# A change to a kernel

A Trainium2 kernel in raw Bass. Each change is traced through the code before it is run; then its result is given, and at the end why.

## The inputs

From the reference program:

~~~python
kernel_name = 'mk_flamingo_gated_d2_seqx_r8_54fc59'
~~~

The reference program's inputs, by name, type and shape:

~~~text
x: float32 [8, 128, 256]
fside_S2_0: float32 [128]
ctx_2048: float32 [8, 128, 256]
mask_Bx1x2048_fk1: float32 [8, 1, 256]
g_xattn: float32 [2]
g_ffn: float32 [2]
L0_xattn_k: float32 [16, 256]
L0_ffn_kernel: float32 [256, 256]
L0_ffn_bias: float32 [256]
L1_xattn_Wq: float32 [128, 128]
L1_xattn_bq: float32 [128]
L1_xattn_Wk: float32 [128, 128]
L1_xattn_bk: float32 [128]
L1_xattn_Wv: float32 [128, 128]
L1_xattn_bv: float32 [128]
L1_ffn_gate_w: float32 [8, 256]
L1_ffn_w_gate: float32 [8, 256, 176]
L1_ffn_w_up: float32 [8, 256, 176]
L1_ffn_w_down: float32 [8, 176, 256]
L1_ffn_sw_gate: float32 [256, 704]
L1_ffn_sw_up: float32 [256, 704]
L1_ffn_sw_down: float32 [704, 256]
L1_ffn_shared_gate_w: float32 [256, 1]
~~~

## The kernel

This version passes the check below. Parts that the changes do not touch are left out, as marked.

~~~python
import concourse.bass as bass
from concourse import mybir
from contextlib import ExitStack
B, TOK, L = 8, 128, 256
NH0, HD0 = 16, 8
NH1, HD1 = 16, 8
NE, EI, SI = 8, 176, 704
NI = NE * EI + SI
NCH = -(-NI // 128)
WCOLS = 2 * 128 + 2 * 128 + L + 128
NEG = 1000000.0
QMAX = 127.0
ROUND = 12582912.0
EPS = 1e-05
NU = 2 * B
HU = NH1 // 2
def flamingo_program(nc, x, ctx, ctxT, mask, maskT, kpad, skip, gains, kern, biasq, wqkvT, bqk, bv,
                     routerT, wpack, ident_d, heads_d, earlier_d, out):
    f32, f32r, bf16 = mybir.dt.float32, mybir.dt.float32r, mybir.dt.bfloat16
    ALU, ACT, AX = mybir.AluOpType, mybir.ActivationFunctionType, mybir.AxisListType
    ds = bass.ds
    stack = ExitStack()
    with stack:
        def sb(name, shape, dt=f32):
            return stack.enter_context(nc.sbuf_tensor(name, shape, dt))
        def sem(name):
            return stack.enter_context(nc.semaphore(name))
        X = sb("X", [128, B, L])
        C = sb("C", [128, B, L])
        XN = sb("XN", [128, B, L])
        CT = sb("CT", [128, 2, B, TOK])
        VT = sb("VT", [128, 2, B, TOK])
        OT = sb("OT", [128, 2, B, TOK])
        CG = sb("CG", [128, B, L])
        T = sb("T", [128, 4, L])
        KVP = sb("KVP", [128, 4, 1024])
        ident = sb("ident", [128, 128])
# ... lines 38 to 57 left out
        MB = sb("MB", [128, B, L])
        msk = sb("msk", [B, L])
        HI = sb("HI", [128, B, L], f32r)
        LO = sb("LO", [128, B, L], f32r)
        VA = sb("VA", [128, 2 * B, NH1, 16])
        VR = sb("VR", [128, 2, 2, NH1, 16])
        QS = [sb(f"QS{j}", [128, HU, L], f32r) for j in range(4)]
        KS = [sb(f"KS{j}", [128, HU, L], f32r) for j in range(4)]
        negm = sb("negm", [128, 2, HU, 2])
        mT = sb("mT", [16, 2, 2, 128], f32r)
        osb = sb("osb", [128, 2, 4, L])
        rden = sb("rden", [128, 2, L])
        def row(t):
            return t.rearrange("p h l -> p (h l)")
# ... lines 72 to 75 left out
        nd = T[:, :, :].rearrange("p (r s) l -> p r s l", r=2)
        qb = T[:, :, :].rearrange("p j l -> p (j l)").bitcast(bf16).rearrange("p (b l) -> p b l", b=B)
        qbT = VR[:, :, :, :, :].rearrange("p r k h c -> p (r k h c)").bitcast(bf16).rearrange("p (k b t) -> p k b t", k=2, b=B)
        CR = VA[:, 0:B, :, :].rearrange("p b h c -> p (b h c)").rearrange("p (k b t) -> p k b t", k=2, b=B)
        KF = OT[:, :, :, :].rearrange("p k b t -> p (k b t)")
        VF = VT[:, :, :, :].rearrange("p k b t -> p (k b t)")
        QF = row(CG[:, :, :])
        AQ = row(QS[3][0:B, 0:6, :]).rearrange("p (r l) -> p r l", r=6)
        AK = row(KS[3][0:B, 0:6, :]).rearrange("p (r l) -> p r l", r=6)
        EXPS = [KVP[:, 2 * r:2 * r + 2, :].rearrange("p a n -> p (a n)") for r in range(2)]
        XT = VT
        XTH = row(HI[:, :, :]).rearrange("p (k t) -> p k t", k=2)
        XTL = row(LO[:, :, :]).rearrange("p (k t) -> p k t", k=2)
        WST = [KVP[:, r, 0:WCOLS] for r in range(2)]
        SIL = [KVP[:, 2, r * 512:(r + 1) * 512] for r in range(2)]
        TU = [KVP[:, 3, r * 512:(r + 1) * 512] for r in range(2)]
        HH = [osb[:, 0, 2 * r:2 * r + 2, :].rearrange("p a l -> p (a l)") for r in range(2)]
        WHI = [row(QS[r][:, :, :])[:, 0:WCOLS] for r in range(2)]
        WLO = [row(KS[r][:, :, :])[:, 0:768] for r in range(2)]
        HHI = [row(QS[2][:, :, :])[:, r * 512:(r + 1) * 512] for r in range(2)]
        HLO = [row(KS[2][:, :, :])[:, r * 512:(r + 1) * 512] for r in range(2)]
        CBT = row(QS[3][:, :, :])[:, 0:1024]
        ZR = row(KS[3][:, :, :])[:, 0:512]
# ... lines 99 to 101 left out
        LG = sb("LG", [128, B, NE + 1])
        EX = sb("EX", [128, B, NE])
        early = sb("early", [128, NE, NE])
        rank = sb("rank", [128, B, NE])
        CB = sb("CB", [128, B, NE + 1])
        PS = stack.enter_context(nc.psum_tensor("PS", [128, 8, 512], f32))
        def banks(a, n):
            return PS[:, a:a + n, :].rearrange("p a c -> p (a c)")
        def scratch(name, shape):
            return nc.dram_tensor(name, shape, f32, kind="Internal").ap()
        q_dram = scratch("q_dram", [2, 128, B * L])
        k_dram = scratch("k_dram", [2, 128, B * L])
        aq_dram = scratch("aq_dram", [B, 6, L])
        ak_dram = scratch("ak_dram", [B, 6, L])
        m_dram = scratch("m_dram", [NU, 2, 16, 128])
        o_dram = scratch("o_dram", [B, 2, 128, L])
        names = """x_in ctx_in ctxT_in consts_in kern_in attn_in mask_in router_in
            consts_done wq_done tanh_done var_done rstd_done xn_done vt_ps vt_done vc_done g_ps cg_done
            dstep astep pstep kt_ps diag_done sk_ps kq_done kv_done y_ps yx_done ot_part ot_ps x1_done
            kp_ps k_done k_hi k_lo k_out vp_ps v_t v_done va_ones aux_done aux_out zeroed mq_done
            xq_t xq_done qT_ps qT_done f_ps x2_done q_ps q_done q_hi q_lo q_out
            s_ps s_used mx_done mt_done m_out e_ps p_done pv_done o_sb o_out
            vr_done rden_done x3_done xt_ps xt_done xth_done xtl_done l_ps l_done l_exp cb_done
            cbt_ps cbt_done cbt_zero acc_zero zr_done whi_done wlo_done w_used
            guc_g guc_u guc_c sil_done t_done h_done hhi_done hlo_done down_done y_done out_done""".split()
        S = {n: sem(n) for n in names}
        T_in = [sem(f"T_in{j}") for j in range(4)]
        st_in = [sem(f"st_in{j}") for j in range(4)]
        m_in = [sem(f"m_in{j}") for j in range(4)]
        w_in = [sem(f"w_in{j}") for j in range(2)]
        nd_in = [sem(f"nd_in{j}") for j in range(2)]
        block = stack.enter_context(nc.Block())
        def need(eng, name, n):
            if not (isinstance(n, int) and n <= 0):
                eng.wait_ge(S[name], n)
        def after(eng, ins, name, n):
            ins.then_inc(S[name], 1)
            eng.wait_ge(S[name], n)
        class Steps:
            def __init__(self, eng, name):
                self.eng, self.name, self.n = eng, name, 0
            def tick(self, ins):
                ins.then_inc(S[self.name], 1)
                self.n += 1
            def sync(self):
                self.eng.wait_ge(S[self.name], self.n)
            def link(self, ins):
                self.tick(ins)
                self.sync()
        @block.sync
        def _(sp):
# ... lines 153 to 156 left out
            def load_T(i):
                for j in range(4):
                    need(sp, "y_ps", 4 * i + j - 3)
                    sp.dma_start(T[:, j, :], shifted[ds(4 * i + j, 1), :, :].rearrange("h p l -> (h p) l")).then_inc(T_in[j], 16)
            load_T(0)
            with sp.Fori(1, NH0 // 4) as i:
                load_T(i)
            sp.wait_ge(S["aux_done"], 13)
            sp.dma_start(aq_dram, AQ.bitcast(f32)).then_inc(S["aux_out"], 16)
            sp.dma_start(ak_dram, AK.bitcast(f32)).then_inc(S["aux_out"], 16)
            sp.wait_ge(S["k_hi"], 4)
            sp.dma_start(k_dram[0], row(HI[:, :, :]).bitcast(f32)).then_inc(S["k_out"], 16)
            sp.wait_ge(S["k_lo"], 4)
            sp.dma_start(k_dram[1], row(LO[:, :, :]).bitcast(f32)).then_inc(S["k_out"], 16)
            sp.wait_ge(S["q_hi"], 4)
            sp.dma_start(q_dram[0], row(HI[:, :, :]).bitcast(f32)).then_inc(S["q_out"], 16)
            sp.wait_ge(S["q_lo"], 4)
            sp.dma_start(q_dram[1], row(LO[:, :, :]).bitcast(f32)).then_inc(S["q_out"], 16)
            sp.wait_ge(S["k_out"], 32)
            sp.wait_ge(S["q_out"], 32)
            sp.wait_ge(S["aux_out"], 32)
            sp.wait_ge(S["zeroed"], 8)
            def halves(src, b, half):
                v = src.rearrange("s (d h) n -> (s d) h n", h=NH1)
                return v[:, half * HU:(half + 1) * HU, ds(b * L, L)]
            def load_stack(i, j):
                b, half = 2 * i + j // 2, j % 2
                need(sp, "e_ps", 8 * (4 * i + j - 3))
                q, k = halves(q_dram, b, half), halves(k_dram, b, half)
                sp.dma_start(QS[j][0:16, :, :].bitcast(f32), q).then_inc(st_in[j], 16)
                sp.dma_start(QS[j][16:24, :, :].bitcast(f32), q[8:16]).then_inc(st_in[j], 16)
                sp.dma_start(QS[j][24:32, :, :].bitcast(f32), q[0:8]).then_inc(st_in[j], 16)
                sp.dma_start(KS[j][0:16, :, :].bitcast(f32), k).then_inc(st_in[j], 16)
                sp.dma_start(KS[j][16:32, :, :].bitcast(f32), k).then_inc(st_in[j], 16)
                for dst, src in ((QS, aq_dram), (KS, ak_dram)):
                    rows = src[ds(b, 1), :, :].rearrange("b r t -> (b r) t").unsqueeze(1).to_broadcast([6, HU, L])
                    sp.dma_start(dst[j][32:38, :, :].bitcast(f32), rows).then_inc(st_in[j], 16)
            def move_max(i, j):
                u = 4 * i + j
                sp.wait_ge(S["mt_done"], 2 * u + 2)
                sp.dma_start(m_dram[ds(u, 1)].rearrange("u r s t -> (u r) s t"), mT[:, j % 2, :, :].bitcast(f32)).then_inc(S["m_out"], 16)
                sp.wait_ge(S["m_out"], 16 * u + 16)
                sp.dma_start(QS[j][36:38, :, :].bitcast(f32).rearrange("p h (c t) -> p (h c) t", c=2),
                             m_dram[ds(u, 1)].rearrange("u r s t -> (u s) r t")).then_inc(m_in[j], 16)
            def store_o(b, r):
                sp.wait_ge(S["o_sb"], 4 * b + 4)
                for g in range(4):
                    for s in range(2):
                        dst = o_dram[ds(b, 1), s].rearrange("b (a c d) t -> (b c) d a t", a=4, c=4)[g]
                        sp.dma_start(dst, osb[32 * g + 8 * s:32 * g + 8 * s + 8, r, :, :]).then_inc(S["o_out"], 16)
            def load_nd(b, r):
                sp.wait_ge(S["o_out"], 128 * b + 128)
                need(sp, "x3_done", 3 * (b - 1) + 1)
                sp.dma_start(nd[:, r, :, :], o_dram[ds(b, 1)].rearrange("b s c t -> (b c) s t")).then_inc(nd_in[r], 16)
            for j in range(4):
                load_stack(0, j)
            move_max(0, 0)
            move_max(0, 1)
            def sp_unit(i, j, first, last):
                b = 2 * i + j // 2
                if j % 2 == 0 and not (first and j == 0):
                    store_o(b - 1, (j // 2 + 1) % 2)
                if not last:
                    load_stack(i + 1, j)
                if not (last and j >= 2):
                    move_max(i + (j + 2) // 4, (j + 2) % 4)
                if j % 2 == 1 and not (first and j == 1):
                    load_nd(b - 1, (j // 2 + 1) % 2)
            for j in range(4):
# ... lines 226 to 232 left out
            load_nd(B - 1, 1)
            sp.wait_ge(S["x3_done"], 3 * B + 1)
            def load_w(i, r):
                need(sp, "whi_done", 2 * i + r - 1)
                need(sp, "wlo_done", 2 * i + r - 1)
                sp.dma_start(WST[r], wpack[ds(2 * i + r, 1), :, :].rearrange("c p n -> (c p) n")).then_inc(w_in[r], 16)
# ... lines 239 to 249 left out
        def _(act):
# ... lines 251 to 278 left out
            for n in range(4):
                act.wait_ge(S["q_done"], n + 1)
                act.activation(row(HI[:, :, :])[:, n * 512:(n + 1) * 512], QF[:, n * 512:(n + 1) * 512], ACT.Copy).then_inc(S["q_hi"], 1)
            def exps(i, j, q):
                u = 4 * i + j
                for g in range(4):
                    act.wait_ge(S["e_ps"], 8 * u + 4 * q + g + 1)
                    if g == 0:
                        need(act, "pv_done", 2 * u + q - 1)
                    act.activation(EXPS[q][:, 512 * g:512 * g + 512], PS[:, 4 + g % 2, :], ACT.Exp).then_inc(S["p_done"], 1)
            def evac_o(i, j, q):
                u, grp = 4 * i + j, 2 * (j % 2) + q
                act.wait_ge(S["pv_done"], 2 * u + q + 1)
                if grp == 0:
                    need(act, "o_out", 128 * (2 * i + j // 2 - 1))
                act.activation(osb[:, j // 2, grp, :], PS[:, 6 + q, 0:L], ACT.Copy).then_inc(S["o_sb"], 1)
            def act_unit(i, j, first):
                exps(i, j, 0)
                if not (first and j == 0):
                    evac_o(i + (j - 1) // 4, (j - 1) % 4, 1)
                exps(i, j, 1)
                evac_o(i, j, 0)
# ... lines 301 to 315 left out
            def split_w(i, r):
                c = 2 * i + r
                act.wait_ge(w_in[r], 16 * i + 16)
                need(act, "down_done", 2 * (c - 1))
                act.activation(WHI[r], WST[r], ACT.Copy).then_inc(S["whi_done"], 1)
            def act_group(i, m):
                n = 4 * i + m
                act.wait_ge(S["guc_g"], n + 1)
                need(act, "t_done", n - 1)
                act.activation(SIL[m % 2], PS[:, 4 + (3 * m) % 4, :], ACT.Silu).then_inc(S["sil_done"], 1)
            def act_hi(i, m):
                n = 4 * i + m
                act.wait_ge(S["h_done"], n + 1)
                need(act, "down_done", n - 1)
                act.activation(HHI[m % 2], HH[m % 2], ACT.Copy).then_inc(S["hhi_done"], 1)
            def act_chunks(i, first=False, last=False):
                for m in range(2 if last else 4):
                    if not (last and m == 1) and m % 2 == 1:
                        split_w(i + (m + 1) // 4, ((m + 1) // 2) % 2)
                    act_group(i, m)
                    act_hi(i, m)
# ... lines 337 to 342 left out
        def _(pool):
            ps = Steps(pool, "pstep")
            def power(k):
                pool.wait_ge(S["var_done"], k)
                pool.tensor_tensor(rstd[:, :], ve[:, :], mhalf[:, :], ALU.pow).then_inc(S["rstd_done"], 1)
# ... lines 348 to 355 left out
            def products(i):
                for j in range(4):
                    h = 4 * i + j
                    need(pool, "y_ps", h - 1)
                    v = vt16[:, :, ds(h * HD0, HD0)].unsqueeze(2).to_broadcast([128, 2 * B, HD0, HD0])
                    c = cr16[:, :, ds(h * HD0, HD0)].unsqueeze(3).to_broadcast([128, 2 * B, HD0, HD0])
                    o = KVP[:, j % 2, :].rearrange("p (n j i) -> p n j i", n=2 * B, j=HD0)
                    pool.tensor_tensor(o, v, c, ALU.mult).then_inc(S["kv_done"], 1)
# ... lines 364 to 368 left out
            def a(ins):
                aux[0] += 1
                after(pool, ins, "aux_done", aux[0])
# ... lines 372 to 380 left out
            a(pool.tensor_tensor(AK[:, 1, :], mtmp[:, 1, :], AK[:, 0, :].bitcast(f32), ALU.subtract))
            a(pool.tensor_tensor(AK[:, 3, :], mtmp[:, 1, :], AK[:, 0, :].bitcast(f32), ALU.subtract))
            a(pool.memset(AK[:, 4:6, :].bitcast(f32), 1.0))
            a(pool.memset(VA[:, :, :, 8:16], 1.0))
            power(2)
            for n in range(4):
                c = slice(n * 512, (n + 1) * 512)
                pool.wait_ge(S["k_hi"], n + 1)
                pool.tensor_tensor(row(LO[:, :, :])[:, c], KF[:, c], row(HI[:, :, :])[:, c].bitcast(f32), ALU.subtract).then_inc(S["k_lo"], 1)
            pool.wait_ge(S["v_t"], 4)
            for n in range(4):
                v = VF[:, n * 512:(n + 1) * 512].rearrange("p (n h d) -> p n h d", n=4, h=NH1)
                m = smt[:, 4 * n:4 * n + 4].unsqueeze(2).unsqueeze(3).to_broadcast([128, 4, NH1, HD1])
                pool.tensor_tensor(VA[:, 4 * n:4 * n + 4, :, 0:HD1], v, m, ALU.mult).then_inc(S["v_done"], 1)
            pool.wait_ge(S["aux_out"], 32)
            for t in QS + KS:
                pool.memset(row(t[:, :, :]).bitcast(f32), 0.0).then_inc(S["zeroed"], 1)
            power(3)
            pool.wait_ge(S["k_out"], 32)
            for n in range(4):
                c = slice(n * 512, (n + 1) * 512)
                pool.wait_ge(S["q_hi"], n + 1)
                pool.tensor_tensor(row(LO[:, :, :])[:, c], QF[:, c], row(HI[:, :, :])[:, c].bitcast(f32), ALU.subtract).then_inc(S["q_lo"], 1)
            pool.wait_ge(S["tanh_done"], 1)
            after(pool, pool.tensor_scalar(row(MB[:, :, :]), row(MB[:, :, :]), tg[:, 1:2], None, ALU.mult), "x3_done", 1)
            pool.wait_ge(S["v_done"], 4)
            def copy_v(b, r):
                need(pool, "pv_done", 4 * (b - 1))
                pool.tensor_copy(VR[:, r, :, :, :].rearrange("p k h c -> p (k h c)"),
                                 VA[:, ds(2 * b, 2), :, :].rearrange("p k h c -> p (k h c)")).then_inc(S["vr_done"], 1)
            def add_attention(b, r):
                pool.wait_ge(S["rden_done"], b + 1)
                n = nd[:, r, 0, :]
                after(pool, pool.tensor_tensor(n, n, rden[:, r, :], ALU.mult), "x3_done", 3 * b + 2)
                after(pool, pool.tensor_tensor(n, n, MB[:, ds(b, 1), :].rearrange("p b l -> p (b l)"), ALU.mult), "x3_done", 3 * b + 3)
                xb = X[:, ds(b, 1), :].rearrange("p b l -> p (b l)")
                pool.tensor_tensor(xb, xb, n, ALU.add).then_inc(S["x3_done"], 1)
            copy_v(0, 0)
            copy_v(1, 1)
            def pool_pair(i):
                for r in range(2):
                    copy_v(2 * i + r, r)
                    add_attention(2 * i + r - 2, r)
# ... lines 424 to 431 left out
            def split_low(i, r):
                c = 2 * i + r
                pool.wait_ge(S["whi_done"], c + 1)
                pool.tensor_tensor(WLO[r], WST[r][:, 0:768], WHI[r][:, 0:768].bitcast(f32), ALU.subtract).then_inc(S["wlo_done"], 1)
# ... lines 436 to 442 left out
        def _(dve):
            st = Steps(dve, "dstep")
            link, tick = st.link, st.tick
            def backwards(t):
                return t.rearrange("p b (k l) -> p b k l", k=2)[:, :, :, 127::-1]
            def layer_norm(k):
                for b in range(B):
                    tick(dve.bn_stats(bst[:, b, :], X[:, b, :]))
                st.sync()
                for b in range(B):
                    tick(dve.bn_aggr(mv[:, b, :], bst[:, b, :]))
                st.sync()
                dve.tensor_scalar(ve[:, :], mv[:, :, 1], EPS, None, ALU.add).then_inc(S["var_done"], 1)
                dve.wait_ge(S["rstd_done"], k)
                for b in range(B):
                    xb = X[:, b:b + 1, :]
                    xb, o = (backwards(xb), XN[:, b:b + 1, :].rearrange("p b (k l) -> p b k l", k=2)) if k == 1 else (xb, XN[:, b:b + 1, :])
                    dve.tensor_scalar(o, xb, mv[:, b, 0:1], rstd[:, b:b + 1],
                                      ALU.subtract, ALU.mult).then_inc(S["xn_done"], 1)
            def scale_of(amax, scale, inv, zero):
                link(dve.tensor_scalar(zero, amax, 0.0, None, ALU.is_equal))
                link(dve.scalar_tensor_tensor(out=scale, in0=amax, scalar=1.0 / QMAX, in1=zero, op0=ALU.mult, op1=ALU.add))
                if inv is not None:
                    link(dve.reciprocal(inv, scale))
# ... lines 467 to 499 left out
            def gate_rows(i):
                for j in range(4):
                    h, r = 4 * i + j, j % 2
                    dve.wait_ge(S["y_ps"], h + 1)
                    need(dve, "ot_part", h - 1)
                    c = ct16[:, :, ds(h * HD0, HD0)].unsqueeze(2).to_broadcast([128, 2 * B, HD0, HD0])
                    y = banks(2 * r, 2).rearrange("p (n j i) -> p n j i", n=2 * B, j=HD0)
                    yx = KVP[:, 2 + r, :].rearrange("p (n j i) -> p n j i", n=2 * B, j=HD0)
                    after(dve, dve.tensor_tensor(yx, y, c, ALU.mult), "yx_done", h + 1)
                    dve.tensor_reduce(ot16[:, :, ds(h * HD0, HD0)], yx, AX.X, ALU.add).then_inc(S["ot_part"], 1)
# ... lines 510 to 564 left out
            st.sync()
            dve.tensor_tensor(row(X[:, :, :]), row(X[:, :, :]), QF, ALU.add).then_inc(S["x2_done"], 1)
            dve.wait_ge(S["x2_done"], 1)
            layer_norm(3)
# ... lines 569 to 571 left out
                dve.wait_ge(S["q_ps"], n + 1)
                dve.scalar_tensor_tensor(out=QF[:, c], in0=PS[:, n, :], scalar=bqk_sb[:, 0:1], in1=row(MB[:, :, :])[:, c],
                                         op0=ALU.add, op1=ALU.mult).then_inc(S["q_done"], 1)
            def maxima(i, j):
                u = 4 * i + j
                for k in range(4):
                    dve.wait_ge(S["s_ps"], 5 * u + k + 1)
                    if k == 0:
                        need(dve, "s_ps", 5 * (u - 1))
                    half, hb = k // 2, 4 * (k % 2)
                    after(dve, dve.tensor_reduce(negm[:, j % 2, hb:hb + 4, half], banks(2 * ((5 * j + k) % 2), 2).rearrange("p (h s) -> p h s", h=4),
                                                 AX.X, ALU.max, negate=True), "s_used", 4 * u + k + 1)
            def split_max(i, j):
                u = 4 * i + j
                dve.wait_ge(S["s_ps"], 5 * u + 5)
                need(dve, "m_out", 16 * (u - 1))
                src = banks(2 * ((5 * j + 4) % 2), 1)[0:16, 0:128]
                after(dve, dve.tensor_copy(mT[:, j % 2, 0, :], src), "mt_done", 2 * u + 1)
                dve.tensor_tensor(mT[:, j % 2, 1, :], src, mT[:, j % 2, 0, :].bitcast(f32), ALU.subtract).then_inc(S["mt_done"], 1)
            def reciprocal_of(i, r):
                b = 2 * i + r
                dve.wait_ge(nd_in[r], 16 * i + 16)
                dve.reciprocal(rden[:, r, :], nd[:, r, 1, :]).then_inc(S["rden_done"], 1)
            dve.wait_ge(S["q_done"], 4)
            for j in range(2):
                maxima(0, j)
                split_max(0, j)
            def dve_unit(i, j, first, last):
                if not (last and j >= 2):
                    i2, j2 = i + (j + 2) // 4, (j + 2) % 4
                    maxima(i2, j2)
                    split_max(i2, j2)
                if j % 2 == 0 and not first:
                    reciprocal_of(i - 1, j // 2)
            for j in range(4):
                dve_unit(0, j, True, False)
            with dve.Fori(1, B // 2 - 1) as i:
                for j in range(4):
# ... lines 610 to 612 left out
            reciprocal_of(B // 2 - 1, 0)
            reciprocal_of(B // 2 - 1, 1)
            dve.wait_ge(S["x3_done"], 3 * B + 1)
            dve.wait_ge(S["q_out"], 32)
            layer_norm(4)
            xt = VF.rearrange("p (k t) -> p k t", k=2)
            for n in range(4):
                c = slice((n % 2) * 512, (n % 2 + 1) * 512)
                dve.wait_ge(S["xt_done"], n + 1)
                after(dve, dve.tensor_copy(XTH[:, n // 2, c], xt[:, n // 2, c]), "xth_done", n + 1)
                dve.tensor_tensor(XTL[:, n // 2, c], xt[:, n // 2, c], XTH[:, n // 2, c].bitcast(f32), ALU.subtract).then_inc(S["xtl_done"], 1)
            dve.wait_ge(S["l_ps"], 1)
            link(dve.tensor_copy(LG[:, :, :], PS[:, 4, 0:B * (NE + 1)].rearrange("p (b e) -> p b e", b=B)))
            lg = LG[:, :, 0:NE]
            after(dve, dve.tensor_reduce(small[:, 14, :], lg, AX.X, ALU.max), "l_done", 1)
            after(dve, dve.tensor_tensor(EX[:, :, :], lg, small[:, 14, :].unsqueeze(2).to_broadcast([128, B, NE]), ALU.subtract), "l_done", 2)
# ... lines 629 to 643 left out
            dve.tensor_tensor(CB[:, :, 0:NE], EX[:, :, :], small[:, 15, :].unsqueeze(2).to_broadcast([128, B, NE]), ALU.mult).then_inc(S["cb_done"], 1)
            dve.wait_ge(S["cbt_done"], 1)
            dve.tensor_tensor(CBT[32:32 + NE + 1, :], banks(5, 2)[0:NE + 1, :], CBT[0:NE + 1, :].bitcast(f32), ALU.subtract).then_inc(S["cbt_done"], 1)
            def gate_hidden(i, m):
                n = 4 * i + m
                dve.wait_ge(S["sil_done"], n + 1)
                dve.wait_ge(S["guc_u"], n + 1)
                after(dve, dve.tensor_tensor(TU[m % 2], SIL[m % 2], PS[:, 4 + (3 * m + 1) % 4, :], ALU.mult), "t_done", n + 1)
                dve.wait_ge(S["guc_c"], n + 1)
                need(dve, "hlo_done", n - 1)
                dve.tensor_tensor(HH[m % 2], TU[m % 2], PS[:, 4 + (3 * m + 2) % 4, :], ALU.mult).then_inc(S["h_done"], 1)
                dve.wait_ge(S["hhi_done"], n + 1)
                need(dve, "down_done", n - 1)
                dve.tensor_tensor(HLO[m % 2], HH[m % 2], HHI[m % 2].bitcast(f32), ALU.subtract).then_inc(S["hlo_done"], 1)
# ... lines 658 to 669 left out
        def _(pe):
# ... lines 671 to 693 left out
            def convolve(i):
                for j in range(4):
                    h, r = 4 * i + j, j % 2
                    pe.wait_ge(T_in[j], 16 * i + 16)
                    pe.wait_ge(S["kv_done"], h + 1)
                    need(pe, "yx_done", h - 1)
                    kv = KVP[:, r, :].rearrange("p (k n) -> p k n", k=2)
                    near, far = T[:, j, 0:128], T[:, j, 128:256]
                    mm(PS[:, 2 * r, :], near, kv[:, 0, :], start=True, stop=True)
                    mm(PS[:, 2 * r + 1, :], far, kv[:, 0, :], start=True, stop=False)
                    mm(PS[:, 2 * r + 1, :], near, kv[:, 1, :], start=False, stop=True).then_inc(S["y_ps"], 1)
# ... lines 705 to 741 left out
            for n in range(4):
                pe.wait_ge(S["xn_done"], 2 * B + 2 * n + 2)
                mm(PS[:, n, :], W3[:, 0, :], row(XN[:, :, :])[:, n * 512:(n + 1) * 512], start=True, stop=True).then_inc(S["q_ps"], 1)
            def max_tile(i, j, k):
                u = 4 * i + j
                if k == 0:
                    pe.wait_ge(st_in[j], 112 * i + 112)
                need(pe, *(("s_used", 4 * u), ("mt_done", 2 * u), ("s_used", 4 * u + 1), ("s_used", 4 * u + 2))[k])
                for n in range(4):
                    h, half = 4 * (k % 2) + n, k // 2
                    last = mm(banks(2 * ((5 * j + k) % 2), 2)[:, n * L:(n + 1) * L], QS[j][:, h, half * 128:(half + 1) * 128],
                              KS[j][:, h, :], start=True, stop=True)
                last.then_inc(S["s_ps"], 1)
            def turn_max(i, j):
                u = 4 * i + j
                pe.wait_ge(S["s_used"], 4 * u + 4)
                pe.transpose(banks(2 * ((5 * j + 4) % 2), 1)[0:16, 0:128], negm[:, j % 2, :, :].rearrange("p h c -> p (h c)"),
                             ident[:, :]).then_inc(S["s_ps"], 1)
            def scores(i, j, q):
                u = 4 * i + j
                if q == 0:
                    pe.wait_ge(m_in[j], 16 * i + 16)
                for g in range(4):
                    need(pe, "p_done", 8 * u + 4 * q + g - 1)
                    for k in range(2):
                        last = mm(PS[:, 4 + g % 2, k * L:(k + 1) * L], KS[j][:, 4 * q + g, k * 128:(k + 1) * 128],
                                  QS[j][:, 4 * q + g, :], start=True, stop=True)
                    last.then_inc(S["e_ps"], 1)
            def weigh(i, j, q):
                u = 4 * i + j
                if q == 0 and j % 2 == 0:
                    pe.wait_ge(S["vr_done"], 2 * i + j // 2 + 1)
                pe.wait_ge(S["p_done"], 8 * u + 4 * q + 4)
                need(pe, "o_sb", 2 * u + q - 1)
                for k in range(2):
                    for g in range(4):
                        h = 8 * (j % 2) + 4 * q + g
                        last = mm(PS[32 * g:32 * g + 16, 6 + q, 0:L], VR[:, (j // 2) % 2, k, h, :],
                                  EXPS[q][:, 512 * g + k * L:512 * g + (k + 1) * L], start=(k == 0), stop=(k == 1))
                last.then_inc(S["pv_done"], 1)
            def pe_unit(i, j, first, last):
                more = not (last and j >= 2)
                i2, j2 = i + (j + 2) // 4, (j + 2) % 4
                if more:
                    max_tile(i2, j2, 0)
                    max_tile(i2, j2, 1)
                scores(i, j, 0)
                if more:
                    max_tile(i2, j2, 2)
                if not (first and j == 0):
                    weigh(i + (j - 1) // 4, (j - 1) % 4, 1)
                if more:
                    max_tile(i2, j2, 3)
                scores(i, j, 1)
                weigh(i, j, 0)
                if more:
                    turn_max(i2, j2)
            pe.wait_ge(S["q_done"], 4)
            for j in range(2):
                for k in range(4):
                    max_tile(0, j, k)
                turn_max(0, j)
            for j in range(4):
                pe_unit(0, j, True, False)
            with pe.Fori(1, B // 2 - 1) as i:
# ... lines 807 to 811 left out
            for n in range(4):
                k = n // 2
                for b in range(4 * (n % 2), 4 * (n % 2) + 4):
                    pe.wait_ge(S["xn_done"], 3 * B + b + 1)
                    last = pe.transpose(PS[:, n, (b % 4) * 128:(b % 4 + 1) * 128], XN[:, b, k * 128:(k + 1) * 128], ident[:, :])
                last.then_inc(S["xt_ps"], 1)
            pe.wait_ge(S["xt_done"], 4)
            pe.wait_ge(S["router_in"], 32)
# ... lines 820 to 849 left out
            def down(i, m):
                n, r, t = 4 * i + m, m // 2, m % 2
                pe.wait_ge(S["hhi_done"], n + 1)
                pe.wait_ge(S["hlo_done"], n + 1)
                for b in range(4):
                    o = PS[:, 2 * t + b // 2, (b % 2) * L:(b % 2 + 1) * L]
                    c = slice(128 * b, 128 * b + 128)
                    mm(o, HHI[m % 2][:, c], WHI[r][:, 512:768], start=False, stop=False, skip_group_check=True)
                    mm(o, HHI[m % 2][:, c], WLO[r][:, 512:768], start=False, stop=False, skip_group_check=True)
                    last = mm(o, HLO[m % 2][:, c], WHI[r][:, 512:768], start=False, stop=False, skip_group_check=True)
                last.then_inc(S["down_done"], 1)
            def pe_chunks(i):
                for m in range(4):
                    gate_up(i + (m + 1) // 4, (m + 1) % 4)
                    down(i, m)
# ... lines 865 to 871 left out
def kernel(**inputs):
# ... lines 873 to 879 left out
    def hidden(experts, shared):
        w = np.concatenate([experts.transpose(1, 0, 2).reshape(L, NE * EI), shared, np.zeros((L, pad), f)], 1)
        return w.reshape(2, 128, NCH, 128).transpose(2, 1, 0, 3).reshape(NCH, 128, 256)
# ... lines 883 to 906 left out
    args = [nc.dram_tensor(n, v.shape, mybir.dt.from_np(v.dtype), kind="ExternalInput").ap() for n, v in arrays.items()]
    out = nc.dram_tensor("out", (B, TOK, L), mybir.dt.float32, kind="ExternalOutput").ap()
# ... lines 909 to 912 left out
~~~

## The check

Each version is built for the chip and then run in the instruction-level simulator with its race detector on. The run must end, and the outputs must be finite and agree with the reference within bounds. A version can fail by a data race, a semaphore race, a deadlock, NaN or inf, wrong values, a read of memory that it has not written, or a refusal by the build. The simulator fills memory that was never written with NaN and refuses most reads of bytes that still belong to an earlier tile. The race detector takes semaphore waits and drains, with what follows from them, as order. Queue order serves between TensorE's matmuls and transposes, except in the row-tile case below; on another engine it does not order a compute instruction's write after an earlier compute instruction's read, whatever the distance. It also counts as data races, when nothing orders them, two engines on one PSUM bank and 32-partition quadrant, reads included; two matmuls from different row tiles of one tiling mode into one bank and quadrant; and two Pool instructions in which different Q7 cores both read or both write the same 16 partitions, the cores being counted from each operand's start partition. A wait on an engine's compute instruction covers its earlier compute instructions. Most reads of SBUF or PSUM bytes last written under another tensor's name are refused, padding included.

## Change 1, to the kernel above

~~~diff
--- before.py
+++ after.py
@@ -109,19 +109,18 @@
             return PS[:, a:a + n, :].rearrange("p a c -> p (a c)")
         def scratch(name, shape):
             return nc.dram_tensor(name, shape, f32, kind="Internal").ap()
-        q_dram = scratch("q_dram", [2, 128, B * L])
-        k_dram = scratch("k_dram", [2, 128, B * L])
+        q_dram = scratch("q_dram", [B, 3, 128, L])
+        k_dram = scratch("k_dram", [B, 2, 128, L])
         aq_dram = scratch("aq_dram", [B, 6, L])
         ak_dram = scratch("ak_dram", [B, 6, L])
-        m_dram = scratch("m_dram", [NU, 2, 16, 128])
-        o_dram = scratch("o_dram", [B, 2, 128, L])
+        o_dram = scratch("o_dram", [B, 128, 2, L])
         names = """x_in ctx_in ctxT_in consts_in kern_in attn_in mask_in router_in
             consts_done wq_done tanh_done var_done rstd_done xn_done vt_ps vt_done vc_done g_ps cg_done
             dstep astep pstep kt_ps diag_done sk_ps kq_done kv_done y_ps yx_done ot_part ot_ps x1_done
             kp_ps k_done k_hi k_lo k_out vp_ps v_t v_done va_ones aux_done aux_out zeroed mq_done
             xq_t xq_done qT_ps qT_done f_ps x2_done q_ps q_done q_hi q_lo q_out
-            s_ps s_used mx_done mt_done m_out e_ps p_done pv_done o_sb o_out
-            vr_done rden_done x3_done xt_ps xt_done xth_done xtl_done l_ps l_done l_exp cb_done
+            s_ps s_used mx_done mt_done e_ps p_done pv_done o_sb o_out
+            vr_done turned rden_done x3_done xt_ps xt_done xth_done xtl_done l_ps l_done l_exp cb_done
             cbt_ps cbt_done cbt_zero acc_zero zr_done whi_done wlo_done w_used
             guc_g guc_u guc_c sil_done t_done h_done hhi_done hlo_done down_done y_done out_done""".split()
         S = {n: sem(n) for n in names}
@@ -164,62 +163,58 @@
             sp.wait_ge(S["aux_done"], 13)
             sp.dma_start(aq_dram, AQ.bitcast(f32)).then_inc(S["aux_out"], 16)
             sp.dma_start(ak_dram, AK.bitcast(f32)).then_inc(S["aux_out"], 16)
+            def store_part(dst, part, src):
+                return sp.dma_start(dst[:, part].rearrange("b p t -> p b t"), src[:, :, :].bitcast(f32))
             sp.wait_ge(S["k_hi"], 4)
-            sp.dma_start(k_dram[0], row(HI[:, :, :]).bitcast(f32)).then_inc(S["k_out"], 16)
+            store_part(k_dram, 0, HI).then_inc(S["k_out"], 16)
             sp.wait_ge(S["k_lo"], 4)
-            sp.dma_start(k_dram[1], row(LO[:, :, :]).bitcast(f32)).then_inc(S["k_out"], 16)
+            store_part(k_dram, 1, LO).then_inc(S["k_out"], 16)
             sp.wait_ge(S["q_hi"], 4)
-            sp.dma_start(q_dram[0], row(HI[:, :, :]).bitcast(f32)).then_inc(S["q_out"], 16)
+            store_part(q_dram, 0, HI).then_inc(S["q_out"], 16)
+            store_part(q_dram, 2, HI).then_inc(S["q_out"], 16)
             sp.wait_ge(S["q_lo"], 4)
-            sp.dma_start(q_dram[1], row(LO[:, :, :]).bitcast(f32)).then_inc(S["q_out"], 16)
+            store_part(q_dram, 1, LO).then_inc(S["q_out"], 16)
             sp.wait_ge(S["k_out"], 32)
-            sp.wait_ge(S["q_out"], 32)
+            sp.wait_ge(S["q_out"], 48)
             sp.wait_ge(S["aux_out"], 32)
             sp.wait_ge(S["zeroed"], 8)
-            def halves(src, b, half):
-                v = src.rearrange("s (d h) n -> (s d) h n", h=NH1)
-                return v[:, half * HU:(half + 1) * HU, ds(b * L, L)]
+            def stack_rows(src, parts, b, half, n):
+                v = bass.AP(src.tensor, half * HU * L, [[128 * L, parts * (B - 1) + n], [NH1 * L, 2 * HD1], [1, HU * L]])
+                return v[ds(parts * b, n), :, :]
             def load_stack(i, j):
                 b, half = 2 * i + j // 2, j % 2
                 need(sp, "e_ps", 8 * (4 * i + j - 3))
-                q, k = halves(q_dram, b, half), halves(k_dram, b, half)
-                sp.dma_start(QS[j][0:16, :, :].bitcast(f32), q).then_inc(st_in[j], 16)
-                sp.dma_start(QS[j][16:24, :, :].bitcast(f32), q[8:16]).then_inc(st_in[j], 16)
-                sp.dma_start(QS[j][24:32, :, :].bitcast(f32), q[0:8]).then_inc(st_in[j], 16)
-                sp.dma_start(KS[j][0:16, :, :].bitcast(f32), k).then_inc(st_in[j], 16)
-                sp.dma_start(KS[j][16:32, :, :].bitcast(f32), k).then_inc(st_in[j], 16)
+                sp.dma_start(QS[j][0:32, :, :].bitcast(f32), stack_rows(q_dram, 3, b, half, 2)).then_inc(st_in[j], 16)
+                for r in range(2):
+                    sp.dma_start(KS[j][16 * r:16 * r + 16, :, :].bitcast(f32), stack_rows(k_dram, 2, b, half, 1)).then_inc(st_in[j], 16)
                 for dst, src in ((QS, aq_dram), (KS, ak_dram)):
                     rows = src[ds(b, 1), :, :].rearrange("b r t -> (b r) t").unsqueeze(1).to_broadcast([6, HU, L])
                     sp.dma_start(dst[j][32:38, :, :].bitcast(f32), rows).then_inc(st_in[j], 16)
             def move_max(i, j):
-                u = 4 * i + j
-                sp.wait_ge(S["mt_done"], 2 * u + 2)
-                sp.dma_start(m_dram[ds(u, 1)].rearrange("u r s t -> (u r) s t"), mT[:, j % 2, :, :].bitcast(f32)).then_inc(S["m_out"], 16)
-                sp.wait_ge(S["m_out"], 16 * u + 16)
-                sp.dma_start(QS[j][36:38, :, :].bitcast(f32).rearrange("p h (c t) -> p (h c) t", c=2),
-                             m_dram[ds(u, 1)].rearrange("u r s t -> (u s) r t")).then_inc(m_in[j], 16)
+                sp.wait_ge(S["mt_done"], 2 * (4 * i + j) + 2)
+                for s in range(2):
+                    sp.dma_start(QS[j][36 + s:37 + s, :, :].bitcast(f32).rearrange("p h (c t) -> p (h c) t", c=2),
+                                 mT[:, j % 2, s, :].bitcast(f32)).then_inc(m_in[j], 16)
             def store_o(b, r):
                 sp.wait_ge(S["o_sb"], 4 * b + 4)
-                for g in range(4):
-                    for s in range(2):
-                        dst = o_dram[ds(b, 1), s].rearrange("b (a c d) t -> (b c) d a t", a=4, c=4)[g]
-                        sp.dma_start(dst, osb[32 * g + 8 * s:32 * g + 8 * s + 8, r, :, :]).then_inc(S["o_out"], 16)
+                for c in range(4):
+                    dst = o_dram[ds(b, 1)].rearrange("b (a c d) s t -> (b c) (d s) a t", a=4, c=4)[c]
+                    sp.dma_start(dst, osb[32 * c:32 * c + 16, r, :, :]).then_inc(S["o_out"], 16)
             def load_nd(b, r):
-                sp.wait_ge(S["o_out"], 128 * b + 128)
+                sp.wait_ge(S["o_out"], 64 * b + 64)
                 need(sp, "x3_done", 3 * (b - 1) + 1)
-                sp.dma_start(nd[:, r, :, :], o_dram[ds(b, 1)].rearrange("b s c t -> (b c) s t")).then_inc(nd_in[r], 16)
+                sp.dma_start(nd[:, r, :, :], o_dram[ds(b, 1)].rearrange("b c s t -> (b c) s t")).then_inc(nd_in[r], 16)
             for j in range(4):
                 load_stack(0, j)
             move_max(0, 0)
-            move_max(0, 1)
             def sp_unit(i, j, first, last):
                 b = 2 * i + j // 2
+                if not (last and j == 3):
+                    move_max(i + (j + 1) // 4, (j + 1) % 4)
                 if j % 2 == 0 and not (first and j == 0):
                     store_o(b - 1, (j // 2 + 1) % 2)
                 if not last:
                     load_stack(i + 1, j)
-                if not (last and j >= 2):
-                    move_max(i + (j + 2) // 4, (j + 2) % 4)
                 if j % 2 == 1 and not (first and j == 1):
                     load_nd(b - 1, (j // 2 + 1) % 2)
             for j in range(4):
@@ -290,7 +285,7 @@
                 u, grp = 4 * i + j, 2 * (j % 2) + q
                 act.wait_ge(S["pv_done"], 2 * u + q + 1)
                 if grp == 0:
-                    need(act, "o_out", 128 * (2 * i + j // 2 - 1))
+                    need(act, "o_out", 64 * (2 * i + j // 2 - 1))
                 act.activation(osb[:, j // 2, grp, :], PS[:, 6 + q, 0:L], ACT.Copy).then_inc(S["o_sb"], 1)
             def act_unit(i, j, first):
                 exps(i, j, 0)
@@ -381,7 +376,7 @@
             a(pool.tensor_tensor(AK[:, 1, :], mtmp[:, 1, :], AK[:, 0, :].bitcast(f32), ALU.subtract))
             a(pool.tensor_tensor(AK[:, 3, :], mtmp[:, 1, :], AK[:, 0, :].bitcast(f32), ALU.subtract))
             a(pool.memset(AK[:, 4:6, :].bitcast(f32), 1.0))
-            a(pool.memset(VA[:, :, :, 8:16], 1.0))
+            a(pool.memset(VA[:, :, :, :].rearrange("p n h (d s) -> p n h d s", s=2)[:, :, :, :, 1], 1.0))
             power(2)
             for n in range(4):
                 c = slice(n * 512, (n + 1) * 512)
@@ -391,7 +386,8 @@
             for n in range(4):
                 v = VF[:, n * 512:(n + 1) * 512].rearrange("p (n h d) -> p n h d", n=4, h=NH1)
                 m = smt[:, 4 * n:4 * n + 4].unsqueeze(2).unsqueeze(3).to_broadcast([128, 4, NH1, HD1])
-                pool.tensor_tensor(VA[:, 4 * n:4 * n + 4, :, 0:HD1], v, m, ALU.mult).then_inc(S["v_done"], 1)
+                o = VA[:, 4 * n:4 * n + 4, :, :].rearrange("p n h (d s) -> p n h d s", s=2)[:, :, :, :, 0]
+                pool.tensor_tensor(o, v, m, ALU.mult).then_inc(S["v_done"], 1)
             pool.wait_ge(S["aux_out"], 32)
             for t in QS + KS:
                 pool.memset(row(t[:, :, :]).bitcast(f32), 0.0).then_inc(S["zeroed"], 1)
@@ -572,37 +568,43 @@
                 dve.wait_ge(S["q_ps"], n + 1)
                 dve.scalar_tensor_tensor(out=QF[:, c], in0=PS[:, n, :], scalar=bqk_sb[:, 0:1], in1=row(MB[:, :, :])[:, c],
                                          op0=ALU.add, op1=ALU.mult).then_inc(S["q_done"], 1)
-            def maxima(i, j):
+            def maximum(i, j, k):
                 u = 4 * i + j
-                for k in range(4):
-                    dve.wait_ge(S["s_ps"], 5 * u + k + 1)
-                    if k == 0:
-                        need(dve, "s_ps", 5 * (u - 1))
-                    half, hb = k // 2, 4 * (k % 2)
-                    after(dve, dve.tensor_reduce(negm[:, j % 2, hb:hb + 4, half], banks(2 * ((5 * j + k) % 2), 2).rearrange("p (h s) -> p h s", h=4),
-                                                 AX.X, ALU.max, negate=True), "s_used", 4 * u + k + 1)
+                dve.wait_ge(S["s_ps"], 4 * u + k + 1)
+                if k == 0:
+                    need(dve, "turned", u - 1)
+                half, hb = k // 2, 4 * (k % 2)
+                dve.tensor_reduce(negm[:, j % 2, hb:hb + 4, half], banks(2 * (k % 2), 2).rearrange("p (h s) -> p h s", h=4),
+                                  AX.X, ALU.max, negate=True).then_inc(S["s_used"], 1)
             def split_max(i, j):
                 u = 4 * i + j
-                dve.wait_ge(S["s_ps"], 5 * u + 5)
-                need(dve, "m_out", 16 * (u - 1))
-                src = banks(2 * ((5 * j + 4) % 2), 1)[0:16, 0:128]
+                dve.wait_ge(S["turned"], u + 1)
+                if not (isinstance(i, int) and i == 0 and j < 2):
+                    dve.wait_ge(m_in[(j + 2) % 4], 32 * (i + j // 2))
+                src = PS[0:16, 6 + j % 2, L:L + 128]
                 after(dve, dve.tensor_copy(mT[:, j % 2, 0, :], src), "mt_done", 2 * u + 1)
                 dve.tensor_tensor(mT[:, j % 2, 1, :], src, mT[:, j % 2, 0, :].bitcast(f32), ALU.subtract).then_inc(S["mt_done"], 1)
             def reciprocal_of(i, r):
-                b = 2 * i + r
                 dve.wait_ge(nd_in[r], 16 * i + 16)
                 dve.reciprocal(rden[:, r, :], nd[:, r, 1, :]).then_inc(S["rden_done"], 1)
             dve.wait_ge(S["q_done"], 4)
-            for j in range(2):
-                maxima(0, j)
-                split_max(0, j)
+            for k in range(4):
+                maximum(0, 0, k)
+            split_max(0, 0)
+            for k in range(4):
+                maximum(0, 1, k)
             def dve_unit(i, j, first, last):
-                if not (last and j >= 2):
-                    i2, j2 = i + (j + 2) // 4, (j + 2) % 4
-                    maxima(i2, j2)
-                    split_max(i2, j2)
+                def max_ahead(k):
+                    if not (last and j >= 2):
+                        maximum(i + (j + 2) // 4, (j + 2) % 4, k)
+                max_ahead(0)
+                if not (last and j == 3):
+                    split_max(i + (j + 1) // 4, (j + 1) % 4)
+                max_ahead(1)
+                max_ahead(2)
                 if j % 2 == 0 and not first:
                     reciprocal_of(i - 1, j // 2)
+                max_ahead(3)
             for j in range(4):
                 dve_unit(0, j, True, False)
             with dve.Fori(1, B // 2 - 1) as i:
@@ -613,7 +615,7 @@
             reciprocal_of(B // 2 - 1, 0)
             reciprocal_of(B // 2 - 1, 1)
             dve.wait_ge(S["x3_done"], 3 * B + 1)
-            dve.wait_ge(S["q_out"], 32)
+            dve.wait_ge(S["q_out"], 48)
             layer_norm(4)
             xt = VF.rearrange("p (k t) -> p k t", k=2)
             for n in range(4):
@@ -745,28 +747,27 @@
             def max_tile(i, j, k):
                 u = 4 * i + j
                 if k == 0:
-                    pe.wait_ge(st_in[j], 112 * i + 112)
-                need(pe, *(("s_used", 4 * u), ("mt_done", 2 * u), ("s_used", 4 * u + 1), ("s_used", 4 * u + 2))[k])
+                    pe.wait_ge(st_in[j], 80 * i + 80)
+                need(pe, "s_used", 4 * u + k - 1)
                 for n in range(4):
                     h, half = 4 * (k % 2) + n, k // 2
-                    last = mm(banks(2 * ((5 * j + k) % 2), 2)[:, n * L:(n + 1) * L], QS[j][:, h, half * 128:(half + 1) * 128],
+                    last = mm(banks(2 * (k % 2), 2)[:, n * L:(n + 1) * L], QS[j][:, h, half * 128:(half + 1) * 128],
                               KS[j][:, h, :], start=True, stop=True)
                 last.then_inc(S["s_ps"], 1)
             def turn_max(i, j):
                 u = 4 * i + j
                 pe.wait_ge(S["s_used"], 4 * u + 4)
-                pe.transpose(banks(2 * ((5 * j + 4) % 2), 1)[0:16, 0:128], negm[:, j % 2, :, :].rearrange("p h c -> p (h c)"),
-                             ident[:, :]).then_inc(S["s_ps"], 1)
-            def scores(i, j, q):
-                u = 4 * i + j
-                if q == 0:
-                    pe.wait_ge(m_in[j], 16 * i + 16)
-                for g in range(4):
-                    need(pe, "p_done", 8 * u + 4 * q + g - 1)
-                    for k in range(2):
-                        last = mm(PS[:, 4 + g % 2, k * L:(k + 1) * L], KS[j][:, 4 * q + g, k * 128:(k + 1) * 128],
-                                  QS[j][:, 4 * q + g, :], start=True, stop=True)
-                    last.then_inc(S["e_ps"], 1)
+                need(pe, "mt_done", 2 * (u - 1))
+                pe.transpose(PS[0:16, 6 + j % 2, L:L + 128], negm[:, j % 2, :, :].rearrange("p h c -> p (h c)"),
+                             ident[:, :]).then_inc(S["turned"], 1)
+            def score(i, j, g):
+                if g == 0:
+                    pe.wait_ge(m_in[j], 32 * i + 32)
+                need(pe, "p_done", 8 * (4 * i + j) + g - 1)
+                for k in range(2):
+                    last = mm(PS[:, 4 + g % 2, k * L:(k + 1) * L], KS[j][:, g, k * 128:(k + 1) * 128],
+                              QS[j][:, g, :], start=True, stop=True)
+                last.then_inc(S["e_ps"], 1)
             def weigh(i, j, q):
                 u = 4 * i + j
                 if q == 0 and j % 2 == 0:
@@ -780,27 +781,32 @@
                                   EXPS[q][:, 512 * g + k * L:512 * g + (k + 1) * L], start=(k == 0), stop=(k == 1))
                 last.then_inc(S["pv_done"], 1)
             def pe_unit(i, j, first, last):
-                more = not (last and j >= 2)
-                i2, j2 = i + (j + 2) // 4, (j + 2) % 4
-                if more:
-                    max_tile(i2, j2, 0)
-                    max_tile(i2, j2, 1)
-                scores(i, j, 0)
-                if more:
-                    max_tile(i2, j2, 2)
+                def max_ahead(k):
+                    if not (last and j >= 2):
+                        max_tile(i + (j + 2) // 4, (j + 2) % 4, k)
+                score(i, j, 0)
+                score(i, j, 1)
+                max_ahead(0)
+                if not (last and j == 3):
+                    turn_max(i + (j + 1) // 4, (j + 1) % 4)
+                score(i, j, 2)
                 if not (first and j == 0):
                     weigh(i + (j - 1) // 4, (j - 1) % 4, 1)
-                if more:
-                    max_tile(i2, j2, 3)
-                scores(i, j, 1)
+                score(i, j, 3)
+                max_ahead(1)
+                score(i, j, 4)
+                score(i, j, 5)
+                max_ahead(2)
+                score(i, j, 6)
                 weigh(i, j, 0)
-                if more:
-                    turn_max(i2, j2)
+                score(i, j, 7)
+                max_ahead(3)
             pe.wait_ge(S["q_done"], 4)
-            for j in range(2):
-                for k in range(4):
-                    max_tile(0, j, k)
-                turn_max(0, j)
+            for k in range(4):
+                max_tile(0, 0, k)
+            turn_max(0, 0)
+            for k in range(4):
+                max_tile(0, 1, k)
             for j in range(4):
                 pe_unit(0, j, True, False)
             with pe.Fori(1, B // 2 - 1) as i:
~~~

### Trace

1. The hunks, in order.
- Scratch: `q_dram` becomes [B,3,128,L], `k_dram` [B,2,128,L], `o_dram` [B,128,2,L]. `m_dram` and `m_out` go, and `turned` is new.
- SP stores: three q stores (`q_out` 48) and two k stores, through `store_part`.
- SP loads: `stack_rows` and `load_stack` use five DMAs, so `st_in` steps by 80.
- `move_max`: two direct SBUF to SBUF DMAs, `m_in` by 32. `store_o`: four DMAs, `o_out` by 64. In `sp_unit`, `move_max` now leads by one unit.
- ACT: the `o_out` threshold in `evac_o`.
- Pool: ones and v values interleaved in `VA`.
- DVE: `maximum` per tile on banks 0-3. `split_max` reads `PS[0:16, 6 + j % 2, L:L + 128]`. New interleave.
- PE: `max_tile` on banks 0-3, `turn_max` into bank 6 or 7, `score` per g, new interleave.

2. Does `stack_rows` fetch the right rows in bounds? For q, parts are hi, lo, hi. The first dim steps one part (128·L) with count 3·7+2 = 23. The second steps 16·L with count 16, which spans two parts. Starts 3b and 3b+1 give hi,lo then lo,hi, as the old rows 0:16, 16:24 and 24:32 did. The largest start is 22, reaching parts 22 and 23 of 24. For k the count is 15; start 14 reaches 14 and 15 of 16. Five DMAs of 16 make 80, as `pe.wait_ge(st_in[j], 80 * i + 80)` expects. The shapes [2,16,2048] and [32,8,256] hold the same element count. The passing `m_dram` moves also paired unequal shapes ([2,16,128] with [16,2,128]), so equal counts were accepted there.

3. Does the output layout agree? `VA` now alternates value and one, so a head's 16 output rows are (d s). `store_o` writes `[(d s), a, t]` for group c, and head 8·(j%2)+4q+g equals 4·a+c with a = 2·(j%2)+q, c = g. `load_nd` reads [c, s, t]. Numerator and denominator land in `nd[:, r, 0]` and `nd[:, r, 1]`. Four DMAs give 64 per block, matching `64 * b + 64`.

4. Does `negm` stay safe? `maximum` for unit v at k=0 needs `turned` ≥ v−1, so the transpose of unit v−2, which used the same slot, is done. `turn_max(v)` waits `s_used` 4v+4. `mT` slot reuse: `split_max` at i=0, j=2 waits `m_in[0]` ≥ 32; at i=1, j=0 it waits `m_in[2]` ≥ 32. Both are the full counts of unit v−2's two DMAs. The `QS` rows 36 and 37 are rewritten after `mt_done` of that unit, which follows all four of its max tiles through `s_used` and `turned`.

5. Could the interleave deadlock? In unit 0, PE runs score 0 after `m_in[0]` ≥ 32, supplied by `move_max(0, 0)`, which depends on the prologue's `split_max(0, 0)`. `max_tile` for unit 2, k=0, needs `s_used` 7, supplied by the DVE prologue's `maximum(0, 1, k)`. `turn_max(1)` needs `s_used` 8, also from the prologue. In a middle unit u, DVE waits for `max_tile(u+2, 0)` and then `turned` u+2. PE issues those in the same order. SP's `move_max(u+1)` waits for that split, and stack u+2 was issued in SP unit u−2. No cycle appears in these lines.

6. Banks 0-3: tile k uses bank pair 2·(k%2). `need(pe, "s_used", 4 * u + k - 1)` means the tile two earlier, on the same pair, has been reduced. That closes the pair.

7. Banks 6 and 7: who touches quadrant 0? `turn_max(v)` writes and `split_max(v)` reads bank 6+v%2, partitions 0:16. `weigh(v, q)` writes bank 6+q, with `PS[32 * g:32 * g + 16, 6 + q, 0:L]` at g=0 on partitions 0:16. `evac_o` reads all partitions of bank 6+q on ACT. Columns L:L+128 are disjoint from 0:L, but by the Trainium skill's PSUM page collisions go by bank × 32-partition quadrant, whatever the column.

8. Unit 0 by hand. The split of unit 0 (bank 6) ends before score(0,0) through `mt_done`, the DMA and `m_in[0]`. `turn_max(1)` goes to bank 7 and no `weigh(·,1)` follows in this unit; `weigh(0,0)` is on bank 6. At unit 1, score 0 waits `m_in[1]` ≥ 32, so the split of unit 1 is over before `weigh(0,1)` writes bank 7. Unit 0 is clean.

9. Unit 1 by hand. PE order: scores 0 and 1, `max_tile` (3,0), `turn_max(2)` into bank 6, score 2, `weigh(0,1)`, score 3, `max_tile` (3,1), scores 4 and 5, `max_tile` (3,2), score 6, `weigh(1,0)` into bank 6. DVE order: `maximum` (3,0), then `split_max(2)` reading bank 6 twice, then `maximum` (3,1).
Does any PE wait before `weigh(1,0)` cover `split_max(2)`, that is `mt_done` ≥ 6?
- `turn_max(2)`: `mt_done` ≥ 2, which is only the split of unit 0.
- `max_tile` (3,1): `s_used` ≥ 12, which is `maximum` (2,3).
- `max_tile` (3,2): `s_used` ≥ 13, which is `maximum` (3,0), and it stands before `split_max(2)` on DVE.
- `max_tile` (3,3), `s_used` ≥ 14, would cover the split, but it comes after `weigh(1,0)`.
- scores: `p_done` only, and `m_in[1]`, not `m_in[2]`.
- `weigh(1,0)`: `p_done` ≥ 12 and `o_sb` ≥ 1. ACT reaches these through `e_ps` and `pv_done`, neither of which carries the split of unit 2.
The question stays open in the code: a DVE read and a PE write share bank 6, quadrant 0, with no order.

10. Unit 2. `turn_max(3)` writes bank 7, then after score 2 comes `weigh(1,1)` into bank 7. No `mt_done` wait above `mt_done` ≥ 4 lies between, while the split of unit 3 gives 7 and 8. Here the gap is only one score. `evac_o(1,1)` on ACT waits only `pv_done` ≥ 4, so its read of bank 7 is likewise unordered with the split. The pattern repeats in every later unit with a turn ahead.

11. Could a transitive path through SP help? SP's `move_max(u+1)` does wait for the split, but `m_in[(j+1)%4]` is waited on by PE only at the next unit's score 0. `o_out` waited in `evac_o` stems from `store_o` two blocks back, `st_in` from a load issued after `move_max(u-1)` at most, and `vr_done` from Pool, which waits on older `pv_done`. None reaches it.

12. Weighing. Layout, counts and waits on DRAM, `mT`, `negm` and banks 0-3 hold. The banks shared by the transposed maxima and the attention output lack an order between `split_max` and the following `weigh` and `evac_o`. First reached is unit 1 on bank 6, then unit 2 on bank 7. The forecast is that the race detector reports a PSUM bank conflict. Values would likely be right otherwise, since the columns do not overlap.

Verdict before the run: it fails with a data race (chance of passing: 6 in 100).

### Result

The version failed with a data race.

~~~text
PsumBankConflict: PSUM bank conflict (core 0): PE WRITE(PS) and the earlier Activation READ(PS) both use PSUM bank 6, partitions 0-31, and nothing orders them: the earlier instruction is Activation instruction #39 and engine PE is only synchronized with Activation instructions through #38.
Prior Instruction I-545 : ACT Activation wait:S[pv_done]>=1 out=[dt.float32@osb_set:[[2048, 128], [1, 256]]] in=[dt.float32@PS_set+3072:[[4096, 128], [1, 256]], 0, 1, 0] func=ActivationFunctionType.Copy  update:S[o_sb]++1
Current Instruction I-2360 :  PE Matmult wait:S[mt_done]>=2 out=[dt.float32@PS_set+3328:[[4096, 16], [1, 128]]] in=[dt.float32@ident_set:[[128, 128], [1, 128]], dt.float32@negm_set:[[32, 128], [1, 16]]] start_tensor_calc=True stop_tensor_calc=True is_transpose=True tile_size=(128, 32) tile_position=(0, 0)  update:S[turned]++1
~~~

## Trying a fix

PE's `turn_max(2)`, in unit 1, writes bank 6 at columns `L:L + 128` (offset 3328 = 6·512 + 256). Activation instruction #39 is `evac_o` of unit 0, q=0, reading bank 6 from offset 3072 after `pv_done` 1. The preceding `score(1)` requires `p_done` 8, which reaches only #38, the exponential before that read; `mt_done` 2 and `s_used` 12 do not supply it. The new `turn_max` destination, `PS[0:16, 6 + j % 2, L:L + 128]`, sets this off. The turn needs `o_sb` 2u−3. The same sharing leaves `split_max` unordered before the next `weigh`: on bank 7 in even units, on bank 6 in odd ones. Those need `mt_done` 2u+4, with the unit's own u. All eight banks are busy, so waits keep the change's layout.

~~~diff
--- before.py
+++ after.py
@@ -759,4 +759,5 @@
                 pe.wait_ge(S["s_used"], 4 * u + 4)
                 need(pe, "mt_done", 2 * (u - 1))
+                need(pe, "o_sb", 2 * u - 3)
                 pe.transpose(PS[0:16, 6 + j % 2, L:L + 128], negm[:, j % 2, :, :].rearrange("p h c -> p (h c)"),
                              ident[:, :]).then_inc(S["turned"], 1)
@@ -792,4 +793,6 @@
                 score(i, j, 2)
                 if not (first and j == 0):
+                    if j % 2 == 0:
+                        need(pe, "mt_done", 2 * (4 * i + j) + 4)
                     weigh(i + (j - 1) // 4, (j - 1) % 4, 1)
                 score(i, j, 3)
@@ -799,4 +802,6 @@
                 max_ahead(2)
                 score(i, j, 6)
+                if j % 2 == 1 and not (last and j == 3):
+                    need(pe, "mt_done", 2 * (4 * i + j) + 4)
                 weigh(i, j, 0)
                 score(i, j, 7)
~~~

Each bank now passes in order from evacuation to turn, split, weighing and evacuation. The other parities are covered by `m_in[j]` and `p_done`. The `o_sb` counts come from the preceding unit; the `mt_done` counts come from a turn already issued, and the guard skips the last unit, where 34 would never arrive. No cycle shows. What remains is a second fault behind the first, in the new DRAM layouts or left-out lines. Chance of passing: 85 in 100.

The patched version passed the check.

The pass confirms the waits as a set for the simulator; the patched version was not run on a chip. No run tested the two `mt_done` waits apart from the `o_sb` wait. The patch cures the fault and keeps the new layout. It adds order: a `weigh` on the turned bank now waits for the split, and `turn_max` for an odd `u` also waits for bank 6's evacuation, though it writes bank 7. The calls with `last` set stand in left-out lines, so that the guard fits them rests on the pass.

## Why change 1 failed

The deciding rule, in the check and in the Trainium skill's PSUM page, is bank × 32-partition quadrant, so disjoint columns do not help. Before the change the transposes went to banks 0 and 2, which ACT does not touch in this phase. By the skill an overlap on trn2 raises `PSUM_COLLISION`, with status 1004 and mostly wrong reads. Whether the two meet in time was not run.

The trace in hindsight. Step 7 decided it: shared banks 6 and 7, quadrant 0, columns irrelevant. It listed `evac_o`'s read, but no step asked whether the next `turn_max` waits for it. Step 12 is false in its ranking, "First reached is unit 1 on bank 6" for `split_max` against `weigh`: the unit and bank are right, but the pair reported there is `evac_o` against `turn_max`. The pairs of steps 9 and 10 recount as unordered. They are real second faults that no run reported, and the patched version orders both. It keeps the new DRAM layout and direct `move_max`, so its pass settles those doubts for the simulator.

To carry over. When a small result is moved into spare columns of a PSUM bank that another engine evacuates, check both directions by bank and quadrant: that the new write waits for the last evacuation, and that the next matmul or evacuation there waits for the new read.
